# A change to a kernel

A Trainium2 kernel in raw Bass. Each change is traced through the code before it is run; then its result is given, and at the end why.

## The inputs

From the reference program:

~~~python
kernel_name = 'mk_seq_postln_d1_jaxref_r8_d91f28'
~~~

The reference program's inputs, by name, type and shape:

~~~text
L0_attn_x: float32 [8, 512, 256]
L0_attn_w_qkv: float32 [256, 768]
L0_attn_w_out: float32 [256, 256]
L0_ffn_gate_w: float32 [16, 256]
L0_ffn_gate_b: float32 [16]
L0_ffn_w1: float32 [16, 176, 256]
L0_ffn_b1: float32 [16, 176]
L0_ffn_w2: float32 [16, 256, 176]
L0_ffn_b2: float32 [16, 256]
L0_ffn_w3: float32 [16, 176, 256]
L0_ffn_b3: float32 [16, 176]
L0_ffn_ws1: float32 [352, 256]
L0_ffn_bs1: float32 [352]
L0_ffn_ws2: float32 [256, 352]
L0_ffn_bs2: float32 [256]
L0_ffn_ws3: float32 [352, 256]
L0_ffn_bs3: float32 [352]
~~~

## The kernel

This version passes the check below. Parts that the changes do not touch are left out, as marked.

~~~python
from contextlib import ExitStack
import numpy as np
import concourse.bass as bass
from concourse import mybir
P = 128
B, S, D = 8, 512, 256
HEADS, HD = 16, 16
E, H, HS, TOP_K = 16, 176, 352, 6
KD = D // P
QT = S // P
GH = 4
NG = HEADS // GH
# ... lines 13 to 23 left out
BLOCKS = 208
UNROLL = 8
# ... lines 26 to 124 left out
assert all((e - (E - TOP_K)) * T_ALL >= P * UNROLL * (LATE_TURNS + 1) for e in W_ORDER[W_FRONT - ST:])
# ... lines 126 to 157 left out
def postln_layer(nc, xT, x, wqk, wv, wo, gw, gb, ws, we, b13, b2s, out):
# ... lines 159 to 164 left out
    def sem(name):
        return ctx.enter_context(nc.semaphore(name))
# ... lines 167 to 170 left out
    with ctx:
        x1_d = nc.dram_tensor("x1_d", (T_ALL + P, D), fp32).ap()
        z_d = nc.dram_tensor("z_d", (T_ALL + P, D), fp32).ap()
# ... lines 174 to 190 left out
        combine = sb("combine", [P, UNROLL])
        tokens = sb("tokens", [P, UNROLL], u32)
# ... lines 193 to 232 left out
        before = sa("before", [P, P], bf16)
# ... lines 234 to 277 left out
        y_sb = [sb(f"y_sb{n}", [P, D]) for n in range(4)]
# ... lines 279 to 317 left out
        part_m_done = sem("part_m_done")
        part_l_done = sem("part_l_done")
        stack_loaded = [sem(f"stack_loaded{n}") for n in range(2)]
        sm_full = sem("sm_full")
        sm_free = sem("sm_free")
        shift_step = sem("shift_step")
        shift_loaded = sem("shift_loaded")
        st_full = sem("st_full")
        exp_done = sem("exp_done")
        mask_done = sem("mask_done")
        pv_done = sem("pv_done")
        attn_T_done = sem("attn_T_done")
        rows_full = sem("rows_full")
        rows_used = sem("rows_used")
        recip_done = sem("recip_done")
        t_lo_done = sem("t_lo_done")
        ln_step = sem("ln_step")
        rstd_step = sem("rstd_step")
        x1_done = sem("x1_done")
        x1_stored = sem("x1_stored")
        router_step = sem("router_step")
        router_exp = sem("router_exp")
        rank_step = sem("rank_step")
        index_done = sem("index_done")
        scattered = [sem(f"scattered{n}") for n in range(2)]
        table_step = sem("table_step")
        pad_rows_done = sem("pad_rows_done")
        pad_stored = sem("pad_stored")
        blocks_full = sem("blocks_full")
        blocks_done = sem("blocks_done")
        tables_loaded = sem("tables_loaded")
        passed_dve = sem("passed_dve")
        passed_pool = sem("passed_pool")
        passed_sp = sem("passed_sp")
        wt_loaded = [sem(f"wt_loaded{n}") for n in range(2)]
        small_loaded = sem("small_loaded")
        z_set = sem("z_set")
        wt_hi = sem("wt_hi")
        mask_set = sem("mask_set")
        wt_lo = sem("wt_lo")
        x1T_loaded = [sem(f"x1T_loaded{n}") for n in range(2)]
        late_w_loaded = sem("late_w_loaded")
        late_w_hi = sem("late_w_hi")
        late_w_lo = sem("late_w_lo")
        x1T_hi_done = sem("x1T_hi_done")
        x1T_lo_done = sem("x1T_lo_done")
        late_loaded = [sem(f"late_loaded{n}") for n in range(len(x1T_late))]
        uv_tile_full = sem("uv_tile_full")
        gated_done = sem("gated_done")
        hidden_done = sem("hidden_done")
        h_hi_done = sem("h_hi_done")
        h_lo_done = sem("h_lo_done")
        down_done = sem("down_done")
        z_done = sem("z_done")
        z_stored = [sem(f"z_stored{n}") for n in range(2)]
        xb_loaded = [sem(f"xb_loaded{n}") for n in range(4)]
        xb_used = sem("xb_used")
        xt_full = sem("xt_full")
        x_hi_done = sem("x_hi_done")
        x_lo_done = sem("x_lo_done")
        uv_full = sem("uv_full")
        silu_done = sem("silu_done")
        hb_done = sem("hb_done")
        ht_full = sem("ht_full")
        hb_hi_done = sem("hb_hi_done")
        hb_lo_done = sem("hb_lo_done")
        hb_ones = sem("hb_ones")
        combine_done = sem("combine_done")
        y_full = sem("y_full")
        y_out = sem("y_out")
        added = [sem(f"added{n}") for n in range(2)]
        fin_loaded = [sem(f"fin_loaded{n}") for n in range(HALVES)]
        fin_sum = sem("fin_sum")
        fin_y = sem("fin_y")
        fin_stats_done = sem("fin_stats_done")
        fin_mv_done = sem("fin_mv_done")
        fin_var_done = sem("fin_var_done")
        fin_rstd_done = sem("fin_rstd_done")
        fin_shift_done = sem("fin_shift_done")
        fin_done = sem("fin_done")
        out_stored = sem("out_stored")
        block = ctx.enter_context(nc.Block())
        PARTS3 = ((0, 0), (0, 1), (1, 0))
        LAST = B - 1
        STEPS_R = 11
        STORED = 32
        SCATTERS = QT * TOP_K
        TABLE_STEPS = 11
        RANKED = 3
        def x1T_of(hc):
            return x1T_d[hc // 2, :, :, hc % 2 * HT_TOK:hc % 2 * HT_TOK + HT_TOK]
        def raw_x1T(hc):
            if hc == HC1 + 1:
                return X1T[hc % 2][:, 1].bitcast(fp32), x1T_loaded[hc % 2], 16 * (hc // 2 + 1)
            if hc < HC1 + 1:
                return x1T_raw[hc % 2], x1T_loaded[hc % 2], 16 * (hc // 2 + 1)
            return x1T_late[hc - HC1 - 2], late_loaded[hc - HC1 - 2], 16
        def split_x1_of(T):
            return T // ST + 1 if T % ST == 1 and T // ST + 1 < HALVES else None
        def tokens_of(rows, t):
            return rows[t * S:t * S + S].rearrange("(q p) d -> p q d", p=P)
        def settle(eng, passed):
            eng.sem_inc(passed, 1)
        def moved(j0, k):
            return j0 + (k // UNROLL) * UNROLL, k % UNROLL
        def by_blocks(eng, body):
            for turn in range(LATE_TURNS):
                body(UNROLL * turn, turn == 0, False)
            with eng.Fori(0, BLOCKS // UNROLL - LATE_TURNS - 1) as turn:
                body(UNROLL * turn + LATE_TURNS * UNROLL, False, False)
            body(BLOCKS - UNROLL, False, True)
        @block.sync
        def _(sp):
            sp.dma_start(wqk_raw, wqk).then_inc(wqk_loaded, 16)
            sp.dma_start(xT_raw[:], xT[0]).then_inc(xT_loaded, 16)
            sp.dma_start(wv_raw, wv).then_inc(w_loaded, 16)
            sp.dma_start(wo_raw, wo).then_inc(w_loaded, 16)
            sp.dma_start(gw_raw[:], gw).then_inc(gw_loaded, 16)
            sp.dma_start(gate_b[:], gb).then_inc(gw_loaded, 16)
            def load_stack(nb, par, half):
                stacks = ((stack_q[par], Q_BLOCKS), (stack_k[par], K_BLOCKS))
                for n, part in ((0, 0), (1, 0), (0, 1), (0, 2), (1, 1), (1, 2)):
                    tile = 2 * half + n
                    bank, count = fill_of(tile + 1) if nb == 0 else fill_no(nb - 1, key_of(QK[tile]))
                    ready, value = ((misc_free[bank], count), (part_m_done, 4 * nb + tile + 1),
                                    (part_l_done, 4 * nb + tile + 1))[part]
                    dst, blocks = stacks[n]
                    sp.wait_ge(ready, value)
                    for j in range(len(blocks)):
                        if blocks[j] == part:
                            sp.dma_start(
                                dst[j:STACK:STACK // HD, half * HEADS // 2:(half + 1) * HEADS // 2, :],
                                parts[n][part][:, half, :]).then_inc(stack_loaded[half], 16)
            def load_shift(G, par, gpar, g):
                sp.wait_ge(shift_step, 3 * G + 3)
                for j in range(SHIFT_ROWS):
                    sp.dma_start(
                        stack_q[par][STACK + j:STACK + j + 1, GH * g:GH * g + GH, :], shift_parts[gpar][j][:]
                    ).then_inc(shift_loaded, 16)
            def iteration(b, par):
                last = isinstance(b, int) and b == LAST
# ... lines 459 to 518 left out
                        pad_rows[0:1, e:e + 4], engines=[mybir.EngineType.SP], min_val=0, max_val=UNUSED_ROW,
                        skip_runtime_bounds_check_because="an expert's rows end inside its region")[1]
                    for r in rows:
                        sp.dma_start(xs_d[bass.ds(r, P), :], pad_block[:]).then_inc(pad_stored, 16)
            def load_tables():
                sp.wait_ge(blocks_done, 1)
                for q in range(4):
                    sp.dma_start(tables[0:1, q, :], table_rows[q:q + 1, :]).then_inc(tables_loaded, 16)
            def shared_tiles():
                for i in range(8, W_ON_SP):
                    load_w(i)
                store_pads()
                load_tables()
            def load_late_w(m):
                if m == 0:
                    sp.wait_ge(down_done, T1)
                else:
                    sp.wait_ge(late_w_lo, 2 * m)
                sp.dma_start(late_raw[:], we[W_ORDER[W_FRONT - ST + m]]).then_inc(late_w_loaded, 16)
            def load_blocks(j0, first, last):
                rows = []
                for q in range(0, UNROLL, 4):
                    rows += nc.values_load_multi_w_load_instructions(
                        table[0:1, bass.ds(j0 + q, 4)], engines=[mybir.EngineType.SP], min_val=0,
                        max_val=UNUSED_ROW, skip_runtime_bounds_check_because="clamped to the unused row")[1]
                if first:
                    sp.wait_ge(pad_stored, 16 * (E + 1))
                    for n in range(2):
                        sp.wait_ge(scattered[n], 16 * SCATTERS * (B // 2))
                    sp.wait_ge(x1T_lo_done, HC1 + 1)
                for k in range(UNROLL):
                    if isinstance(j0, int) and j0 + k in LATE_LOAD_AT:
                        load_late_w(LATE_LOAD_AT[j0 + k])
                    if not (first and k < 4):
                        sp.wait_ge(xt_full, j0 + (k - 3))
                        sp.wait_ge(xb_used, j0 + (k - 3))
                    sp.dma_start(xb[k % 4][:], xs_d[bass.ds(rows[k], P), :]).then_inc(xb_loaded[k % 4], 16)
            def load_final(i):
                rows = slice(i * HT_TOK, i * HT_TOK + HT_TOK)
                for dst, src in ((fin_x, x1_d), (fin_z, z_d)):
                    sp.dma_start(dst[i][:], src[rows].rearrange("(q p) d -> p q d", p=P)).then_inc(fin_loaded[i], 16)
            def store_final(k):
                i = FINAL_ORDER[k]
                sp.wait_ge(fin_done, k + 1)
                sp.dma_start(out[i // 2, :, 2 * (i % 2):2 * (i % 2) + 2, :], fin_x[i][:]).then_inc(out_stored, 16)
            table = tables[:].rearrange("o q j -> o (q j)")
            sp.sem_inc(x1_stored, STORED)
            sp.dma_start(bias[:], b13).then_inc(small_loaded, 16)
            sp.dma_start(b2_rows[:], b2s).then_inc(small_loaded, 16)
            for half in range(2):
                load_stack(0, 0, half)
            sp.wait_ge(xT_lo_done, 1)
            sp.dma_start(xT_raw[:], xT[1]).then_inc(xT_loaded, 16)
            load_shift(0, 0, 0, 0)
            sp.wait_ge(small_loaded, 32)
            late = T_ALL + P - HC1 * HT_TOK
            sp.dma_start(z_d[HC1 * HT_TOK:T_ALL + P].rearrange("(q p) d -> p q d", p=P),
                         b2_rows[:].unsqueeze(1).to_broadcast([P, late // P, D])).then_inc(z_set, 16)
            sp.dma_start(x1_d[T_ALL:T_ALL + P], b2_rows[:]).then_inc(z_set, 16)
            sp.wait_ge(cleared, CLEARED)
            sp.wait_ge(consts, CONSTS)
            sp.dma_start(xs_d[UNUSED_ROW:UNUSED_ROW + P, :], pad_block[:]).then_inc(pad_stored, 16)
            for b in range(B):
                iteration(b, b % 2)
            shared_tiles()
            sp.wait_ge(tables_loaded, 64)
            by_blocks(sp, load_blocks)
            sp.wait_ge(y_full, BLOCKS)
            for hc in range(HC1 + 2, HALVES):
                load_x1T(hc)
            for n in range(2):
                sp.wait_ge(added[n], 16 * (BLOCKS // 2))
            for i in FINAL_ORDER:
                load_final(i)
            for k in range(HALVES):
                store_final(k)
            sp.wait_ge(out_stored, 16 * HALVES)
        @block.tensor
        def _(pe):
            def fill(no, banks=shared):
                bank, count = no
                pe.wait_ge(misc_free[bank], count - 1)
                return banks[bank], misc_full[bank]
            def three_pass(dst, lhs, rhs):
                n = 0
                for k in range(KD):
                    for a, b in PARTS3:
                        last = nc.tensor.matmul(dst, lhs(a, k), rhs(b, k), start=n == 0, stop=n == 3 * KD - 1)
                        n += 1
                return last
            def scores_for_max(G, par, g, f):
                n = FILLS * G + f
                bank = n % SM_BANKS
                if n >= SM_BANKS:
                    pe.wait_ge(sm_free, n - (SM_BANKS - 1))
                qt, heads = SCORE_FILLS[f]
                width = P * (qt + 1)
                for i, h in enumerate(heads):
                    head = GH * g + h
                    dst = sm[bank][:, i * width:(i + 1) * width]
                    nc.tensor.matmul(dst, stack_q[par][0:STACK, head, qt * P:qt * P + P],
                                     stack_k[par][0:STACK, head, 0:width], start=True, stop=False)
                    last = nc.tensor.matmul(dst[:, width - P:width], ident_bf[:], causal[:], start=False, stop=True)
                last.then_inc(sm_full, 1)
            def scores(G, par, g, s):
                for f in PROB_FILLS_OF_SUB[s]:
                    kt, heads = PROB_FILLS[f]
                    n = SF * G + f
                    if not (isinstance(n, int) and n < ST_BANKS):
                        pe.wait_ge(exp_done, n - (ST_BANKS - 1))
                    width = S - kt * P
                    for i, h in enumerate(heads):
                        head = GH * g + h
                        last = nc.tensor.matmul(st[f % ST_BANKS][:, i * width:(i + 1) * width],
                                                stack_k[par][0:STACK + SHIFT_ROWS, head, kt * P:kt * P + P],
                                                stack_q[par][0:STACK + SHIFT_ROWS, head, kt * P:S],
                                                start=True, stop=True)
                    last.then_inc(st_full, 1)
            def attend(G, par, g, kt):
                if kt == 0 and not (isinstance(G, int) and G == 0):
                    pe.wait_ge(rows_used, G)
                pe.wait_ge(mask_done, 4 * G + (kt + 1))
                for j in range(GH):
                    last = nc.tensor.matmul(ov[32 * j:32 * j + 32, kt * P:S], values[par][:, kt, GH * g + j, :],
                                            probs[kt][:, j, :], start=kt == 0, stop=kt == QT - 1,
                                            skip_group_check=True)
                last.then_inc(pv_done, 1)
            def project_qk(misc, full, nb, tile):
                if tile == 0:
                    pe.wait_ge(xT_lo_done, nb + 1)
                three_pass(misc, lambda a, k: WQK[a][:, k, tile, :], lambda b, k: XT[b][:, k, :]).then_inc(
                    full, 1)
            def project_v(misc, full, f):
                for j in range(2):
                    qt = 2 * f + j
                    last = three_pass(misc[:, j * D:j * D + D], lambda a, k: XT[a][:, k, qt * P:qt * P + P],
                                      lambda b, k: WV[b][:, k, :])
                last.then_inc(full, 1)
            def transpose_max(misc, full, G, gpar):
                pe.wait_ge(sm_free, FILLS * G + FILLS)
                nc.tensor.transpose(misc[0:E, 0:P], rowmax[gpar][:].rearrange("p h q -> p (h q)"), ident[:]).then_inc(
# ... lines 660 to 776 left out
            def shared_up(T):
# ... lines 778 to 782 left out
                if T in (T1, T1 + 1):
                    pe.wait_ge(hb_done, BLOCKS - 1 + T - T1)
# ... lines 785 to 791 left out
            def shared_down(T):
                t, hc, n = T % ST, T // ST, T % 2
                pe.wait_ge(h_lo_done, T + 1)
                if t == 0 and hc in (HC1, HC1 + 1):
                    pe.wait_ge(y_out, BLOCKS - 1 + hc - HC1)
# ... lines 797 to 854 left out
            def blocks(j0, first, last):
                ats = [] if first else [nc.snap(r, min_val=0, max_val=W_E * (E - 1)) for r in two_before]
                for q in range(0, UNROLL, 4):
                    ats += nc.values_load_multi_w_load_instructions(
                        offsets[0:1, bass.ds(j0 + q, 4)], engines=[mybir.EngineType.PE], min_val=0,
                        max_val=W_E * (E - 1), skip_runtime_bounds_check_because="an expert's number times a size")[1]
                if not first:
                    earlier, ats = ats[:2], ats[2:]
                for k in range(UNROLL):
                    if not isinstance(j0, int) and k == LATE_CHECK:
                        pe.wait_ge(late_w_lo, 2 * LATE_W)
                    block_up(j0, k, ats[k], first)
                    if not (first and k < 1):
                        block_hT(*moved(j0, k - 1), first)
                    if not (last and k >= UNROLL - 2):
                        x_rows(*moved(j0, k + 2))
                    if not (first and k < 2):
                        block_down(*moved(j0, k - 2), ats[k - 2] if k >= 2 else earlier[k], first)
                for r, at in zip(two_before, ats[UNROLL - 2:]):
                    nc.regs_mov(r, at)
# ... lines 875 to 890 left out
            by_blocks(pe, blocks)
            earlier = [nc.snap(r, min_val=0, max_val=W_E * (E - 1)) for r in two_before]
            end = BLOCKS - UNROLL
            shared_up(T1)
            block_hT(end, UNROLL - 1, False)
            block_down(end, UNROLL - 2, earlier[0], False)
            shared_up(T1 + 1)
            block_down(end, UNROLL - 1, earlier[1], False)
# ... lines 899 to 904 left out
        def _(act):
# ... lines 906 to 1004 left out
                            read_attn(G - 1)
                        stage = MISC.get((g, s))
                        if stage and has(b, g, stage):
                            misc_stage(b, 1 - par if stage[0] == "v" else g, stage, fill_no(b, (g, s)))
                        if (g, s) in PARTS_AT and not (whole and b == LAST):
                            middle_part(b + 1, PARTS_AT[g, s])
                        if (g, s) == SOFTMAX_AT and not (whole and b == 0):
                            router_softmax(b - 1)
                        if (g, s) == SPLIT_X_AT and not (whole and b == LAST):
                            split_x(b + 2)
                        if whole and b == LAST and (g, s) in FIRST_W_AT:
                            split_w(FIRST_W_AT[g, s])
                        if whole and b == LAST and (g, s) == SPLIT_FIRST_X1_AT:
                            split_x1(0)
                        probabilities(G, PROB_FILLS_OF_SUB[s][PROBS_AHEAD[g][s]:])
            act.wait_ge(wqk_loaded, 16)
            copy(WQK[0][:].rearrange("p k t m -> p (k t m)"), wqk_raw).then_inc(w_hi_done, 1)
            split_x(0)
            act.wait_ge(w_loaded, 32)
            copy(WV[0][:].rearrange("p k n -> p (k n)"), wv_raw).then_inc(w_hi_done, 1)
            copy(WO[0][:].rearrange("p k n -> p (k n)"), wo_raw).then_inc(w_hi_done, 1)
            act.wait_ge(gw_loaded, 32)
            copy(GW[:, :, 0:E], gw_raw[:]).then_inc(w_hi_done, 1)
            for n, stage in enumerate(PROLOGUE[:-1]):
                misc_stage(-1, 0, stage, fill_of(n + 1), PROLOGUE_BANKS[n])
            split_x(1)
            misc_stage(-1, 3, "m", fill_of(len(PROLOGUE)))
            act.wait_ge(w_lo_done, 4)
            for b in range(B):
                iteration(b, b % 2)
            def epilogue(t):
                if t == ROWS_TILE - 1:
                    read_attn(NG * B - 1)
                for stage in EPILOGUE_AT.get(t, ()):
                    no = epilogue_fill(stage)
                    misc_stage(B, 0, stage, no, shared_late[no[0]])
            def silu(T):
                n = T % 2
                act.wait_ge(uv_tile_full, T + 1)
                if T >= 2:
                    act.wait_ge(h_lo_done, T - 1)
                nc.scalar.activation(hidden[n][:], uv_ps[n][:, 0:HT_TOK], ACT.Silu,
                                     bias=bias[:, 0, T % ST:T % ST + 1]).then_inc(gated_done, 1)
            def high(T):
                act.wait_ge(hidden_done, T + 1)
                if T >= 2:
                    act.wait_ge(down_done, T - 1)
                copy(h_hi[T % 2][:], hidden[T % 2][:]).then_inc(h_hi_done, 1)
            def high_x(j0, k, early):
                act.wait_ge(xt_full, j0 + (k + 1))
                if not (early and k < 2):
                    act.wait_ge(uv_full, j0 + (k - 1))
                copy(xb_hi[k % 2][:], xt_ps[k % 2][:, 0:D].rearrange("p (d t) -> p d t", d=KD)).then_inc(x_hi_done, 1)
            def high_h(j0, k, early):
                act.wait_ge(ht_full, j0 + (k + 1))
                if not (early and k < 2):
                    act.wait_ge(y_full, j0 + (k - 1))
                elif k == 0:
                    act.wait_ge(hb_ones, 2)
                copy(hb_hi[k % 2][0:HK], ht_ps[k % 2][0:HK, 0:D].rearrange("p (d t) -> p d t", d=KD)).then_inc(
                    hb_hi_done, 1)
            def block_silu(j0, k, early):
                act.wait_ge(uv_full, j0 + (k + 1))
                if not (early and k < 2):
                    act.wait_ge(ht_full, j0 + (k - 1))
                nc.scalar.activation(hb[k % 2][:], uv_ps[k % 2][:, 0:H], ACT.Silu).then_inc(silu_done, 1)
            def weigh(j0, k, early):
                act.wait_ge(y_full, j0 + (k + 1))
                act.wait_ge(combine_done, j0 + (k + 1))
                if not (early and k < 4):
                    act.wait_ge(added[k % 2], 8 * j0 + 16 * (k // 2 - 1))
                elif k == 0:
                    for n in range(2):
                        act.wait_ge(z_stored[n], 16 * (HC1 // 2))
                nc.scalar.activation(y_sb[k % 4][:], y_ps[k % 2][:, 0:D], ACT.Copy,
                                     scale=combine[:, k:k + 1]).then_inc(y_out, 1)
            def split_late_w(m, half):
                e = W_ORDER[W_FRONT - ST + m]
                if half == 0:
                    if e == AFTER_RANK:
                        act.wait_ge(index_done, B)
                    if e == AFTER_TABLES:
                        act.wait_ge(blocks_done, 1)
                        act.wait_ge(pad_stored, 16 * (E + 1))
                        act.wait_ge(tables_loaded, 64)
                    if e == AFTER_SCATTER:
                        for n in range(2):
                            act.wait_ge(scattered[n], 16 * SCATTERS * (B // 2))
                    act.wait_ge(late_w_loaded, 16 * (m + 1))
                    copy(w_all[:, e, 0, 0:W2_AT], late_raw[:, 0:W2_AT]).then_inc(late_w_hi, 1)
                else:
                    copy(w_all[:, e, 0, W2_AT:W_COLS], late_raw[:, W2_AT:W_COLS], row_mask[:, 0:1]).then_inc(
                        late_w_hi, 1)
            def blocks(j0, first, last):
                for k in range(UNROLL):
                    if not (first and k < 2):
                        high_h(*moved(j0, k - 2), first)
                    if not (first and k < 3):
                        weigh(*moved(j0, k - 3), first)
                    if not (last and k == UNROLL - 1):
                        high_x(*moved(j0, k + 1), first)
                    block_silu(j0, k, first)
                    if isinstance(j0, int) and j0 + k in LATE_W_AT:
                        split_late_w(*LATE_W_AT[j0 + k])
            def normalized(m):
                i = FINAL_ORDER[m]
                act.wait_ge(fin_shift_done, m // 2 + 1)
                for q in range(HALF):
                    last = nc.scalar.activation(fin_x[i][:, q, :], fin_x[i][:, q, :], ACT.Identity,
                                                bias=fin_shift[:, m, q:q + 1], scale=fin_rstd[:, m, q:q + 1])
                last.then_inc(fin_done, 1)
            act.wait_ge(small_loaded, 32)
            def load_x1T(hc):
                buf, loaded, _ = raw_x1T(hc)
                act.wait_ge(x1_stored, STORED * (hc // 2 + 2))
                act.wait_ge(x1T_lo_done, hc - 1)
                if hc == HC1 + 1:
                    act.wait_ge(uv_tile_full, T1)
                act.dma_start(buf[:], x1T_of(hc)).then_inc(loaded, 16)
            def load_w(i):
                act.wait_ge(wt_lo, i - 1)
                act.dma_start(w_raw[i % 2][:], we[W_ORDER[i - ST]]).then_inc(wt_loaded[i % 2], 16)
            def store_z(hc):
                act.wait_ge(z_done, hc + 1)
                act.dma_start(z_d[hc * HT_TOK:hc * HT_TOK + HT_TOK].rearrange("(q p) d -> p q d", p=P),
                              z_sb[hc % 2][:]).then_inc(z_stored[hc % 2], 16)
            def store_x1(t, tp):
                act.wait_ge(t_lo_done, 4 * t + 4)
                act.dma_start(tokens_of(x1_d, t), x1p[tp][:, :, 0:D]).then_inc(x1_stored, 16)
                act.dma_start(x1T_d[t], t_raw[:]).then_inc(x1_stored, 16)
            for T in range(T1):
                if T == SOFTMAX_TILE:
                    router_softmax(LAST)
                silu(T)
                if T == 0:
                    load_x1T(2)
                if T % ST == ST - 1 and T // ST + 3 < HC1 + 1:
                    load_x1T(T // ST + 3)
                if T >= 1:
                    high(T - 1)
                if split_x1_of(T) is not None:
# ... lines 1146 to 1162 left out
            by_blocks(act, blocks)
            end = BLOCKS - UNROLL
            high_h(end, UNROLL - 2, False)
            weigh(end, UNROLL - 3, False)
            act.wait_ge(late_w_lo, 2 * LATE_W)
            silu(T1)
            high_h(end, UNROLL - 1, False)
            weigh(end, UNROLL - 2, False)
# ... lines 1171 to 1173 left out
            weigh(end, UNROLL - 1, False)
# ... lines 1175 to 1185 left out
        def _(dve):
# ... lines 1187 to 1222 left out
            def misc_stage(b, tp, stage, no):
                t = b - 1
                if stage[0] == "p":
# ... lines 1226 to 1232 left out
                    nc.vector.tensor_tensor(x1p[tp][:, 2 * f:2 * f + 2, 0:D],
                                            banks_of(b)[bank].rearrange("p (q d) -> p q d", q=2),
                                            x_res[:, 2 * f:2 * f + 2, :], ALU.add).then_inc(misc_free[bank], 1)
# ... lines 1236 to 1270 left out
            def route(t, tp, no, part):
                base = STEPS_R * t
                if part == 0:
# ... lines 1274 to 1277 left out
                    nc.vector.tensor_tensor(logits[:], rows[:, :, 0:E], logit_lo[:], ALU.add).then_inc(
# ... lines 1279 to 1293 left out
                elif part == 3:
                    dve.wait_ge(router_step, base + 6)
                    nc.vector.tensor_tensor(biased[:, :, 0:E], gate[:],
                                            gate_b[:].unsqueeze(1).to_broadcast([P, QT, E]),
                                            ALU.add).then_inc(router_step, 1)
# ... lines 1299 to 1303 left out
                else:
# ... lines 1305 to 1310 left out
                    if not (isinstance(t, int) and t < 2):
                        ids = x1p[tp][:, :, ID_COL:ID_COL + 1].bitcast(i32)
                        nc.vector.tensor_scalar(ids, ids, 2 * S, None, ALU.add)
# ... lines 1314 to 1317 left out
            def rank(t, tp, no):
# ... lines 1319 to 1321 left out
                nc.vector.tensor_tensor(place[:], full[:, 0:QT * E].rearrange("p (q e) -> p q e", q=QT),
                                        carry[:].unsqueeze(1).to_broadcast([P, QT, E]), ALU.add).then_inc(rank_step, 1)
                dve.wait_ge(rank_step, RANKED * t + 1)
                nc.vector.tensor_tensor(carry[:], full[:, QT * E:QT * E + E], carry[:], ALU.add).then_inc(
# ... lines 1326 to 1335 left out
            def expert_rows(no):
# ... lines 1337 to 1343 left out
                nc.vector.tensor_scalar(skip[:], n_blocks[:], -float(P), float(CAP), ALU.mult, ALU.add).then_inc(
                    table_step, 1)
                settle(dve, passed_dve)
                nc.vector.tensor_tensor_scan(last_block[:], scan_ones[:], n_blocks[:], 0.0, ALU.mult,
                                             ALU.add).then_inc(table_step, 1)
            def block_rows():
# ... lines 1350 to 1361 left out
                nc.vector.scalar_tensor_tensor(of_block[:, 0:2], block_no[:], float(P), skipped_rows[:], ALU.mult,
                                               ALU.add).then_inc(table_step, 1)
# ... lines 1364 to 1486 left out
            def hide(T):
                n = T % 2
                dve.wait_ge(gated_done, T + 1)
                nc.vector.scalar_tensor_tensor(hidden[n][:], uv_ps[n][:, HT_TOK:2 * HT_TOK],
                                               bias[:, 1, T % ST:T % ST + 1], hidden[n][:], ALU.add,
# ... lines 1492 to 1496 left out
            def shared_out(hc):
# ... lines 1498 to 1500 left out
                nc.vector.tensor_tensor(z_sb[hc % 2][:], y_ps[hc % 2].rearrange("p (q d) -> p q d", q=HALF),
                                        b2_rows[:].unsqueeze(1).to_broadcast([P, HALF, D]), ALU.add).then_inc(z_done, 1)
# ... lines 1503 to 1526 left out
            def blocks(j0, first, last):
                for k in range(UNROLL):
                    if not (first and k < 2):
                        low_h(*moved(j0, k - 2))
                    if not (last and k == UNROLL - 1):
                        low_x(*moved(j0, k + 1), first)
                        weights_of(*moved(j0, k + 1))
                    block_hide(j0, k)
                    if isinstance(j0, int) and j0 + k in LATE_W_AT:
                        split_late_w(*LATE_W_AT[j0 + k])
            def final_stats(m):
                i = FINAL_ORDER[m]
                dve.wait_ge(fin_sum, m + 1)
                if i >= HC1:
                    dve.wait_ge(down_done, ST * (i + 1))
                    nc.vector.tensor_tensor(fin_x[i][:], y_ps[i % 2].rearrange("p (q d) -> p q d", q=HALF), fin_x[i][:],
                                            ALU.add).then_inc(z_done, 1)
# ... lines 1544 to 1552 left out
                if m % 2:
                    two = slice(m - 1, m + 1)
                    dve.wait_ge(fin_mv_done, m + 1)
                    nc.vector.tensor_scalar(fin_var[:, two, :], fin_mv[:, two, :, 1], EPS, None, ALU.add).then_inc(
# ... lines 1557 to 1585 left out
            by_blocks(dve, blocks)
            end = BLOCKS - UNROLL
            low_h(end, UNROLL - 2)
            hide(T1)
            low_h(end, UNROLL - 1)
# ... lines 1591 to 1607 left out
        def _(pool):
# ... lines 1609 to 1630 left out
            def inverse_std(ready, step, c):
# ... lines 1632 to 1634 left out
                nc.gpsimd.tensor_scalar(var_eps[:, tiles], mean_var[:, tiles, 1], EPS, None, ALU.add).then_inc(
# ... lines 1636 to 1652 left out
                            last_part(b + 1, PARTS_AT[g, s])
                        scatters = SCATTERS_LAST if b == LAST else SCATTERS_AT
                        if (g, s) in scatters and not (whole and b < 2):
                            done = sum(scatters[k] for k in scatters if k < (g, s))
                            for n in range(done, done + scatters[g, s]):
                                scatter(b - 2, par, n)
            def scatter(t, tp, n):
                if n == 0:
                    pool.wait_ge(index_done, t + 1)
                    settle(pool, passed_pool)
                nc.gpsimd.indirect_dma_start(
                    out=xs_d[:, :], out_offset=bass.IndirectOffsetOnAxis(ap=index[tp][:, n:n + 1], axis=0),
                    in_=x1p[tp][:, n // TOP_K, :], in_offset=None).then_inc(scattered[tp], 16)
            nc.gpsimd.memset(ident[:], 0.0).then_inc(cleared, 1)
            nc.gpsimd.memset(ident_bf[:], 0.0).then_inc(cleared, 1)
            nc.gpsimd.memset(causal[:], 0.0).then_inc(cleared, 1)
            nc.gpsimd.memset(half_neg[:], -0.5)
            for n in range(2):
                nc.gpsimd.memset(values[n][:, :, :, HD:32], 0.0).then_inc(cleared, 1)
            nc.gpsimd.memset(before[:], 1.0).then_inc(cleared, 1)
            nc.gpsimd.memset(pad_block[:], 0.0).then_inc(cleared, 1)
            for n in range(2):
                nc.gpsimd.memset(x1p[n][:, :, ID_COL:PAY], 0.0).then_inc(cleared, 1)
            pool.wait_ge(cleared, CLEARED)
            for m in (ident, ident_bf):
                nc.gpsimd.affine_select(out=m[:], in_=m[:], pattern=[[-1, P]], compare_op=ALU.not_equal, fill=1.0,
                                        base=0, channel_multiplier=1).then_inc(consts, 1)
            nc.gpsimd.affine_select(out=causal[:], in_=causal[:], pattern=[[-1, P]], compare_op=ALU.is_ge,
                                    fill=MASKED, base=0, channel_multiplier=1).then_inc(consts, 1)
            for n in range(2):
                nc.gpsimd.memset(values[n][:, :, :, HD:HD + 1], 1.0).then_inc(consts, 1)
            nc.gpsimd.affine_select(out=before[:], in_=before[:], pattern=[[1, P]], compare_op=ALU.is_gt, fill=0.0,
                                    base=0, channel_multiplier=-1).then_inc(consts, 1)
            nc.gpsimd.iota(pad_block[:, ID_COL:ID_COL + 1].bitcast(i32), pattern=[[1, 1]], base=T_ALL,
                           channel_multiplier=1).then_inc(consts, 1)
            for n in range(2):
                nc.gpsimd.iota(x1p[n][:, :, ID_COL:ID_COL + 1].bitcast(i32), pattern=[[P, QT]], base=n * S,
                               channel_multiplier=1).then_inc(consts, 1)
            nc.gpsimd.iota(carry[:], pattern=[[CAP, E]], base=1, channel_multiplier=0,
                           allow_small_or_imprecise_dtypes=True).then_inc(consts, 1)
            nc.gpsimd.iota(step[:], pattern=[[CAP, E], [P, T_ALL // P]], base=1, channel_multiplier=0,
                           allow_small_or_imprecise_dtypes=True).then_inc(consts, 1)
            nc.gpsimd.iota(block_no[:], pattern=[[P, 2]], base=0, channel_multiplier=1,
                           allow_small_or_imprecise_dtypes=True).then_inc(consts, 1)
            nc.gpsimd.iota(expert_no[:], pattern=[[1, E]], base=0, channel_multiplier=0,
                           allow_small_or_imprecise_dtypes=True).then_inc(consts, 1)
            for tile in range(4):
                last_part(0, tile)
            split_x(1)
            for b in range(B):
                iteration(b, b % 2)
            def low(T):
                pool.wait_ge(h_hi_done, T + 1)
                nc.gpsimd.tensor_tensor(h_lo[T % 2][:], hidden[T % 2][:], h_hi[T % 2][:].bitcast(fp32),
                                        ALU.subtract).then_inc(h_lo_done, 1)
            def bias_rows():
                pool.wait_ge(wt_lo, W_FRONT)
                for n in range(2):
                    pool.wait_ge(scattered[n], 16 * SCATTERS * (B // 2))
                for n in range(2):
                    nc.gpsimd.memset(hb_hi[n][P // 2:P, KD - 1, :].bitcast(fp32), 0.0).then_inc(cleared, 1)
                pool.wait_ge(cleared, CLEARED + 2)
                for n in range(2):
                    ones_at = hb_hi[n][BIAS_AT:P, KD - 1, :]
                    nc.gpsimd.affine_select(out=ones_at, in_=ones_at.bitcast(fp32), pattern=[[0, P]],
                                            compare_op=ALU.is_ge, fill=1.0, base=1,
                                            channel_multiplier=-1).then_inc(hb_ones, 1)
            def add_rows(j0, k, early):
                pool.wait_ge(y_out, j0 + (k + 1))
                if not (early and k < 2):
                    pool.wait_ge(added[k % 2], 8 * j0 + 16 * (k // 2))
                elif k == 0:
                    for n in range(2):
                        pool.wait_ge(z_stored[n], 16 * (HC1 // 2))
                    pool.wait_ge(z_set, 32)
                else:
                    pool.wait_ge(x1_stored, STORED * (B + 1))
                settle(pool, passed_pool)
                nc.gpsimd.indirect_dma_start(
                    out=(x1_d, z_d)[k % 2][:, :], out_offset=bass.IndirectOffsetOnAxis(ap=tokens[:, k:k + 1], axis=0),
                    in_=y_sb[k % 4][:], in_offset=None, compute_op=ALU.add).then_inc(added[k % 2], 16)
            def blocks(j0, first, last):
                for k in range(UNROLL):
                    add_rows(j0, k, first)
            def final_sum(m):
                i = FINAL_ORDER[m]
                pool.wait_ge(fin_loaded[i], 32)
                nc.gpsimd.tensor_tensor(fin_x[i][:], fin_x[i][:], fin_z[i][:], ALU.add).then_inc(fin_sum, 1)
            for n in range(SCATTERS):
                if n == SCATTERS_UP_TO_INVERSE:
                    inverse_std(ln_step, rstd_step, LAST)
                scatter(LAST - 1, 1 - LAST % 2, n)
            for n in range(SCATTERS):
                scatter(LAST, LAST % 2, n)
            bias_rows()
            by_blocks(pool, blocks)
            def final_inverse(k):
                two = slice(2 * k, 2 * k + 2)
                pool.wait_ge(fin_var_done, k + 1)
                nc.gpsimd.tensor_tensor(fin_rstd[:, two, :], fin_var[:, two, :],
                                        half_neg[:].rearrange("p (m q) -> p m q", q=HALF), ALU.pow).then_inc(
                    fin_rstd_done, 1)
            for T in range(DVE_LOW_UP_TO, FINAL_FROM + HALVES):
                m = T - FINAL_FROM
                if T < T_SH:
                    low(T)
                if m == 0:
                    final_sum(0)
                    final_sum(1)
                if m >= 2 and m % 2 == 0:
                    final_inverse((m - 2) // 2)
                if m + 2 < HALVES:
                    final_sum(m + 2)
            final_inverse(HALVES // 2 - 1)
def laid_out(i):
    f = {k: np.asarray(v) for k, v in i.items()}
    x = f["L0_attn_x"]
    wqkv = f["L0_attn_w_qkv"].reshape(KD, P, 3, 2, HEADS // 2, HD)
    wqk = wqkv[:, :, 0:2].transpose(1, 0, 3, 2, 5, 4).reshape(P, KD * 4 * P)
    wv = f["L0_attn_w_qkv"].reshape(KD, P, 3, D)[:, :, 2].transpose(1, 0, 2).reshape(P, KD * D)
    ws = np.zeros((ST, P, 6, P), np.float32)
    b13 = np.zeros((P, 2, ST), np.float32)
    padded = np.zeros((ST * P, D), np.float32)
    for n, (w, bias) in enumerate((("L0_ffn_ws1", "L0_ffn_bs1"), ("L0_ffn_ws3", "L0_ffn_bs3"))):
        padded[0:HS] = f[w]
        ws[:, :, 2 * n:2 * n + 2, :] = padded.reshape(ST, P, KD, P).transpose(0, 3, 2, 1)
        column = np.zeros(ST * P, np.float32)
        column[0:HS] = f[bias]
        b13[:, n, :] = column.reshape(ST, P).T
    padded[0:HS] = f["L0_ffn_ws2"].T
    ws[:, :, 4:6, :] = padded.reshape(ST, P, KD, P)
    we = np.zeros((E, P, W_COLS), np.float32)
    for n, name in enumerate(("L0_ffn_w1", "L0_ffn_w3")):
        w = f[name].transpose(0, 2, 1).reshape(E, KD, P, H)
        for k in range(KD):
            we[:, :, k * UP + n * H:k * UP + n * H + H] = w[:, k]
    w2 = f["L0_ffn_w2"].transpose(0, 2, 1).reshape(E, KD, HK, D)
    for k in range(KD):
        we[:, 0:HK, W2_AT + k * D:W2_AT + k * D + D] = w2[:, k]
    for row in range(2):
        we[:, BIAS_AT + row, W2_AT:W2_AT + H] = f["L0_ffn_b1"]
        we[:, BIAS_AT + row, W2_AT + H:W2_AT + UP] = f["L0_ffn_b3"]
        we[:, BIAS_AT + 2 + row, W2_AT + D:W_COLS] = f["L0_ffn_b2"]
    return {
        "xT": np.concatenate([x, x[:1]]).reshape(B + 1, S, KD, P).transpose(0, 3, 2, 1),
        "x": x.reshape(B, QT, P, D).transpose(0, 2, 1, 3),
        "wqk": wqk,
        "wv": wv,
        "wo": f["L0_attn_w_out"].reshape(KD, P, D).transpose(1, 0, 2).reshape(P, KD * D),
        "gw": f["L0_ffn_gate_w"].T.reshape(KD, P, E).transpose(1, 0, 2),
        "gb": np.broadcast_to(f["L0_ffn_gate_b"], (P, E)),
        "ws": ws,
        "we": we,
        "b13": b13,
        "b2s": np.broadcast_to(f["L0_ffn_bs2"], (P, D)),
    }
def kernel(**inputs):
    import concourse.bacc as bacc
    from concourse.bass_utils import run_bass_kernel_spmd as run
    nc = bacc.Bacc("TRN2", target_bir_lowering=False, num_devices=1)
    arrays, args = {}, {}
    for name, a in laid_out(inputs).items():
        a = np.ascontiguousarray(a)
        arrays[f"in_{name}"] = a
        args[name] = nc.dram_tensor(f"in_{name}", a.shape, mybir.dt.from_np(a.dtype), kind="ExternalInput").ap()
# ... lines 1818 to 1821 left out
~~~

## The check

Each version is built for the chip and then run in the instruction-level simulator with its race detector on. The run must end, and the outputs must be finite and agree with the reference within bounds. A version can fail by a data race, a semaphore race, a deadlock, NaN or inf, wrong values, a read of memory that it has not written, or a refusal by the build. The simulator fills memory that was never written with NaN and refuses most reads of bytes that still belong to an earlier tile.

## Change 1, to the kernel above

~~~diff
--- before.py
+++ after.py
@@ -385,7 +385,7 @@
         combine_done = sem("combine_done")
         y_full = sem("y_full")
         y_out = sem("y_out")
-        added = [sem(f"added{n}") for n in range(2)]
+        added = [sem(f"added{n}") for n in range(4)]
         fin_loaded = [sem(f"fin_loaded{n}") for n in range(HALVES)]
         fin_sum = sem("fin_sum")
         fin_y = sem("fin_y")
@@ -586,8 +586,8 @@
             sp.wait_ge(y_full, BLOCKS)
             for hc in range(HC1 + 2, HALVES):
                 load_x1T(hc)
-            for n in range(2):
-                sp.wait_ge(added[n], 16 * (BLOCKS // 2))
+            for n in range(4):
+                sp.wait_ge(added[n], 16 * (BLOCKS // 4))
             for i in FINAL_ORDER:
                 load_final(i)
             for k in range(HALVES):
@@ -1072,7 +1072,7 @@
                 act.wait_ge(y_full, j0 + (k + 1))
                 act.wait_ge(combine_done, j0 + (k + 1))
                 if not (early and k < 4):
-                    act.wait_ge(added[k % 2], 8 * j0 + 16 * (k // 2 - 1))
+                    act.wait_ge(added[k % 4], 4 * j0 + 16 * (k // 4))
                 elif k == 0:
                     for n in range(2):
                         act.wait_ge(z_stored[n], 16 * (HC1 // 2))
@@ -1720,7 +1720,7 @@
             def add_rows(j0, k, early):
                 pool.wait_ge(y_out, j0 + (k + 1))
                 if not (early and k < 2):
-                    pool.wait_ge(added[k % 2], 8 * j0 + 16 * (k // 2))
+                    pass
                 elif k == 0:
                     for n in range(2):
                         pool.wait_ge(z_stored[n], 16 * (HC1 // 2))
@@ -1730,7 +1730,7 @@
                 settle(pool, passed_pool)
                 nc.gpsimd.indirect_dma_start(
                     out=(x1_d, z_d)[k % 2][:, :], out_offset=bass.IndirectOffsetOnAxis(ap=tokens[:, k:k + 1], axis=0),
-                    in_=y_sb[k % 4][:], in_offset=None, compute_op=ALU.add).then_inc(added[k % 2], 16)
+                    in_=y_sb[k % 4][:], in_offset=None, compute_op=ALU.add).then_inc(added[k % 4], 16)
             def blocks(j0, first, last):
                 for k in range(UNROLL):
                     add_rows(j0, k, first)
~~~

### Trace

1. The hunks, in order.
- Semaphores: `added` grows from two to four.
- SP tail: waits on `added[n]` for n in 0..3 at `16 * (BLOCKS // 4)`, before `load_final` reads x1_d and z_d.
- ACT `weigh`: the wait before writing `y_sb[k % 4]` becomes `added[k % 4]` at `4 * j0 + 16 * (k // 4)`.
- Pool `add_rows`: the wait on the earlier accumulate for `not (early and k < 2)` becomes `pass`.
- Pool `add_rows`: the increment goes to `added[k % 4]`.

2. Do the counts agree? BLOCKS = 208, UNROLL = 8. Each turn puts two increments of 16 on each of the four semaphores. Before block j0+k, `added[k % 4]` has been given 16 * (j0/4 + k//4) = 4*j0 + 16*(k//4). At j0=0, k=4 that is 16, which is block 0's DMA and the previous user of `y_sb[0]`. At j0=8, k=0 it is 32: blocks 0 and 4. At j0=200, k=7 it is 816: 51 increments, blocks 3 to 199 in steps of four. The final wait is 16*52 = 832, and 208/4 = 52. The counts match. In the Fori, j0 is a loop expression and 4*j0 is of the same kind as the former 8*j0.

3. Can a semaphore be met by mixed increments? The DMA of block j on `added[j % 4]` is issued after `y_out` reaches j+1. That `y_out` comes from `weigh(j)`, which waited for all earlier increments on the same semaphore. One DMA at a time is in flight per semaphore, so no partial counts mix. This closes.

4. Is `y_sb` reuse safe? `weigh` of block 4 waits for block 0's DMA at 16, and Pool waits for `y_out` >= 5 before block 4's read. Both sides are ordered.

5. What did the removed wait guard? The destination is `(x1_d, z_d)[k % 2]`, with `compute_op=ALU.add`. Formerly block k=2 waited for `added[0] >= 16`, so block 0's accumulate into x1_d had landed before block 2's began. Block 3 likewise waited for block 1 on z_d. At j0=8, k=0 the old wait was 64, for blocks 0, 2, 4 and 6. Now block 2 waits only for `y_out >= 3`.

6. Does another wait supply that order? `y_out >= 3` means `weigh(2)` ran. With early and k=2, `weigh` skips the `added` wait and takes neither branch, needing only `y_full` and `combine_done`. Nothing shown there follows `added[0]`. For block 6, `weigh` waits for `added[2] >= 16`, block 2, but not for block 4 at `added[0] >= 32`. Block 4 is ordered after block 0; blocks 4 and 6 are not ordered. In the middle, at j0=104, blocks 104 and 106 both add into x1_d: `weigh(106)` waits for `added[2]` = 416, blocks up to 102, and not for 104.

7. Does the single Pool queue order them? `settle(pool, passed_pool)` only increments a semaphore and waits for nothing. The Trainium skill's "DMA: Bandwidth & Descriptors" says that two DMAs through one queue are not ordered in completion, and that an accumulate reads its destination and writes it later, so another accumulate's write landing in between is lost; the remedy is a wait on the earlier DMA's semaphore.

8. Do the two touch the same bytes? With TOP_K = 6, a token goes to six experts, each in other blocks. Blocks of one expert hold distinct tokens. Blocks 0 and 2 of the first expert with several blocks would name disjoint rows. But at an expert's boundary, blocks two apart belong to different experts and may share tokens. There are 4096 tokens with ids in scatter order by t, so one expert's last block holds late tokens and the next expert's first holds early ones, which would seldom share. However, blocks padded with unused rows carry ids T_ALL + p from `pad_block`'s iota, and blocks clamped to UNUSED_ROW all add into rows T_ALL to T_ALL+127. The total is 24576 rows = 192 blocks plus up to 16 partial ones, so about 8 trailing unused blocks are likely, all with identical destination rows.

9. Would the check see it? Those rows are never stored, so values would survive. The output expression and `out=` cover the whole of x1_d or z_d, with run-time offsets. Two in-flight read-modify-writes on one DRAM tensor, with no semaphore path between them, are an unordered pair for a detector where their rows overlap, and the padding rows do overlap.

10. Other additions: two more semaphores against the 256 on the core, of which some are reserved; the list printed is below that. The final wait still covers every DMA before `load_final`.

11. Forecast: slot reuse and counts hold. The unordered accumulates of blocks two apart into the same DRAM tensor are met first, at blocks 0 and 2, as a data race; lost sums would come only after it.

Verdict before the run: it fails with a data race (chance of passing: 14 in 100).

### Result

The version failed with a data race.

~~~text
RaceCondition: Single-core race (core 0)
READ(z_d) without proper synchronization with prior op WRITE(z_d) that updates added3 to 400, but this READ only waited on added3 >= 384. Both are SDMA packets (numbered per (queue, engine) ring, over the whole run, in the order their producers registered them): prior is packet #291 on SWDGE queue 0 (qPoolDynamic) engine 5; current is packet #293 on SWDGE queue 0 (qPoolDynamic) engine 9: different SDMA engines of one queue, and nothing but a waited semaphore orders packets across engines. Remedy: wait the earlier DMA's semaphore before issuing the later one, or keep every packet of one destina [cut]
Prior Instruction I-15418 :  PL DMACopy out=[dt.float32@z_d_set:[[256, 4224], [1, 256]]] in=[dt.float32@y_sb3_set:[[256, 128], [1, 256]], dt.uint32@tokens_set+3:[[8, 128], [1, 1]], R[Pool_last_index_15416]] queue=qPoolDynamic mode=Copy oob_is_err=True cce_op=AluOpType.add single_packet=False ant_dge_precooked=False  update:S[added3]+=16
Current Instruction I-15432 :  PL DMACopy out=[dt.float32@z_d_set:[[256, 4224], [1, 256]]] in=[dt.float32@y_sb1_set:[[256, 128], [1, 256]], dt.uint32@tokens_set+5:[[8, 128], [1, 1]], R[Pool_last_index_15430]] queue=qPoolDynamic mode=Copy oob_is_err=True cce_op=AluOpType.add single_packet=False ant_dge_precooked=False  update:S[added1]+=16
~~~

## Why change 1 failed

Another version passed the same check. Against the failing version:

~~~diff
--- before.py
+++ after.py
@@ -385,7 +385,7 @@
         combine_done = sem("combine_done")
         y_full = sem("y_full")
         y_out = sem("y_out")
-        added = [sem(f"added{n}") for n in range(4)]
+        added = [sem(f"added{n}") for n in range(2)]
         fin_loaded = [sem(f"fin_loaded{n}") for n in range(HALVES)]
         fin_sum = sem("fin_sum")
         fin_y = sem("fin_y")
@@ -586,8 +586,8 @@
             sp.wait_ge(y_full, BLOCKS)
             for hc in range(HC1 + 2, HALVES):
                 load_x1T(hc)
-            for n in range(4):
-                sp.wait_ge(added[n], 16 * (BLOCKS // 4))
+            for n in range(2):
+                sp.wait_ge(added[n], 16 * (BLOCKS // 2))
             for i in FINAL_ORDER:
                 load_final(i)
             for k in range(HALVES):
@@ -1072,7 +1072,7 @@
                 act.wait_ge(y_full, j0 + (k + 1))
                 act.wait_ge(combine_done, j0 + (k + 1))
                 if not (early and k < 4):
-                    act.wait_ge(added[k % 4], 4 * j0 + 16 * (k // 4))
+                    act.wait_ge(added[k % 2], 8 * j0 + 16 * (k // 2 - 1))
                 elif k == 0:
                     for n in range(2):
                         act.wait_ge(z_stored[n], 16 * (HC1 // 2))
@@ -1720,7 +1720,7 @@
             def add_rows(j0, k, early):
                 pool.wait_ge(y_out, j0 + (k + 1))
                 if not (early and k < 2):
-                    pass
+                    pool.wait_ge(added[k % 2], 8 * j0 + 16 * (k // 2))
                 elif k == 0:
                     for n in range(2):
                         pool.wait_ge(z_stored[n], 16 * (HC1 // 2))
@@ -1730,7 +1730,7 @@
                 settle(pool, passed_pool)
                 nc.gpsimd.indirect_dma_start(
                     out=(x1_d, z_d)[k % 2][:, :], out_offset=bass.IndirectOffsetOnAxis(ap=tokens[:, k:k + 1], axis=0),
-                    in_=y_sb[k % 4][:], in_offset=None, compute_op=ALU.add).then_inc(added[k % 4], 16)
+                    in_=y_sb[k % 4][:], in_offset=None, compute_op=ALU.add).then_inc(added[k % 2], 16)
             def blocks(j0, first, last):
                 for k in range(UNROLL):
                     add_rows(j0, k, first)
@@ -1745,7 +1745,8 @@
             for n in range(SCATTERS):
                 scatter(LAST, LAST % 2, n)
             bias_rows()
-            by_blocks(pool, blocks)
+            for j0 in range(0, BLOCKS, UNROLL):
+                blocks(j0, j0 == 0, j0 + UNROLL >= BLOCKS)
             def final_inverse(k):
                 two = slice(2 * k, 2 * k + 2)
                 pool.wait_ge(fin_var_done, k + 1)
~~~

The cause is the `pass` that replaced `pool.wait_ge(added[k % 2], 8 * j0 + 16 * (k // 2))` in `add_rows`.

The prior DMA I-15418 uses `y_sb3` and `tokens+3` and takes `added3` to 400. That is 25 increments, hence block 99 (j0 = 96, k = 3). The current DMA I-15432 uses `y_sb1` and `tokens+5`, so k = 5: block 101, since block 109 would come after `weigh(103)`, which waits for `added[3]` at 400. Both accumulate into `z_d`.

The 384 equals the wait of `weigh(99)`, 4\*96, reached through `y_out`. `weigh(101)` waits for `added[1]` at 400, which covers blocks up to 97 and not block 99. The accumulate's read therefore has no order after block 99's write.

The repair restores the wait and the two-way counting. It also replaces `by_blocks(pool, blocks)` with a Python loop over all turns; the first kernel passes with `by_blocks`, so that line is not what cures the race. Block 101 then needs `added[1]` at 8\*96 + 32 = 800, or 50 increments: odd blocks up to 99. This cures the missing order.

The deciding rule is in the message, and in the Trainium skill's "DMA: Bandwidth & Descriptors": one queue does not order a DMA's read after an earlier DMA's write, and a write landing inside another accumulate's read and write is lost.

A chip could lose sums where both DMAs name the same token row and one's write lands between the other's read and write. Whether blocks 99 and 101 share a real token, or only a padding row, is not printed and not run.

The trace in hindsight. Steps 5 to 7 decided it: the removed wait, the lack of a substitute, and the queue giving no order of a read after an earlier write.

Step 2 is false in "51 increments, blocks 3 to 199": 816 is 51 increments, blocks 3 to 203. Blocks 3 to 199 give 50.

Step 11 is false in "are met first, at blocks 0 and 2": the reported pair has `added3` going to 400, block 99, with k = 5 after it.

Step 8's "about 8 trailing unused blocks are likely" was a guess. The result settles that the checker objects.

To carry over. When accumulating DMAs into one DRAM tensor get separate semaphores per source buffer, check that some wait still orders each accumulate after the earlier ones to that destination. Waits that free the source buffer reach only up to the fourth block back here, while the destinations alternate every second.
